# A change to a kernel

A Trainium2 kernel in Tile. Each change is traced through the code before it is run; then its result is given, and at the end why.

## The inputs

From the reference program:

~~~python
kernel_name = 'mk_gnn_preln_d1_gnn_r8_e1dc40'
_drawn_inputs = setup_inputs
def setup_inputs(seed: int=0):
    np.random.seed(seed)
    _w = jnp.asarray
    def _rec_inputs():
        import jax
        import jax.numpy as jnp
        _gk = jax.random.key(seed)
        x = -0.000202 + 1 * jax.random.normal(jax.random.fold_in(_gk, 1), (12500, 128), jnp.float32)
        src = jax.random.randint(jax.random.fold_in(_gk, 2), (200000,), 0, 12500, jnp.int32)
        dst = jax.random.randint(jax.random.fold_in(_gk, 3), (200000,), 0, 12500, jnp.int32)
        _o = jnp.argsort(dst, stable=True)
        src = src[_o]
        dst = dst[_o]
        edge_attr_128 = -8.16379e-05 + 0.999858 * jax.random.normal(jax.random.fold_in(_gk, 12), (200000, 128), jnp.float32)
        edge_weight = jax.random.uniform(jax.random.fold_in(_gk, 13), (200000,), jnp.float32, 0.0, 0.999998)
        return (x, src, dst, edge_attr_128, edge_weight)
    x, src, dst, edge_attr_128, edge_weight = _rec_inputs()
    def _L0_gnn_setup():
        import jax, jax.numpy as jnp
        import numpy as np
        N_NODES = 6250
        N_EDGES = 100000
        D = 128
        EPS = 1e-12
        key = jax.random.key(seed)
        ks = jax.random.split(key, 12)
        s = 1.0 / np.sqrt(D)
        return {'node_features': jax.random.normal(ks[0], (N_NODES, D), jnp.float32), 'edge_features': jax.random.normal(ks[1], (N_EDGES, D), jnp.float32), 'src': jax.random.randint(ks[2], (N_EDGES,), 0, N_NODES, jnp.int32), 'dst': jax.random.randint(ks[3], (N_EDGES,), 0, N_NODES, jnp.int32), 'edge_weight_raw': jax.random.uniform(ks[4], (N_EDGES,), jnp.float32), 'W_pool': jax.random.normal(ks[5], (D, D), jnp.float32) * s, 'b_pool': jnp.zeros((D,), jnp.float32), 'W1_self': jax.random.normal(ks[6], (D, D), jnp.float32) * s, 'W1_neigh': jax.random.normal(ks[7], (D, D), jnp.float32) * s, 'b1': jnp.zeros((D,), jnp.float32), 'W2_self': jax.random.normal(ks[8], (D, D), jnp.float32) * s, 'W2_neigh': jax.random.normal(ks[9], (D, D), jnp.float32) * s, 'b2': jnp.zeros((D,), jnp.float32)}
    _L0_gnn_all = _L0_gnn_setup()
    _L0_gnn_in = {k: v for k, v in _L0_gnn_all.items() if k in ('W_pool', 'b_pool', 'W1_self', 'W1_neigh', 'b1', 'W2_self', 'W2_neigh', 'b2')}
    del _L0_gnn_all
    return {'x': x, 'src': src, 'dst': dst, 'edge_attr_128': edge_attr_128, 'edge_weight': edge_weight, 'L0_gnn_W_pool': _L0_gnn_in['W_pool'], 'L0_gnn_b_pool': _L0_gnn_in['b_pool'], 'L0_gnn_W1_self': _L0_gnn_in['W1_self'], 'L0_gnn_W1_neigh': _L0_gnn_in['W1_neigh'], 'L0_gnn_b1': _L0_gnn_in['b1'], 'L0_gnn_W2_self': _L0_gnn_in['W2_self'], 'L0_gnn_W2_neigh': _L0_gnn_in['W2_neigh'], 'L0_gnn_b2': _L0_gnn_in['b2']}
def setup_inputs(seed=0):
    import zlib
    import numpy as np
    out = dict(_drawn_inputs(seed))
    spreads = {'L0_gnn_b_pool': (0.0, 0.8), 'L0_gnn_b1': (0.0, 0.8), 'L0_gnn_b2': (0.0, 0.1)}
    factors = {'edge_weight': 8.0, 'L0_gnn_W_pool': 8.0, 'L0_gnn_W1_neigh': 8.0, 'L0_gnn_W2_neigh': 8.0}
    for name, (base, spread) in spreads.items():
        noise = np.random.default_rng([zlib.crc32(name.encode()), seed]).standard_normal(out[name].shape)
        drawn = base * np.exp(spread * noise) if base else spread * noise
        out[name] = jnp.asarray(drawn.astype(out[name].dtype))
    for name, factor in factors.items():
        out[name] = (out[name] * factor).astype(out[name].dtype)
    return out
~~~

## The kernel

This version passes the check below. Parts that the changes do not touch are left out, as marked.

~~~python
from contextlib import ExitStack
import concourse.bass as bass
import concourse.tile as tile
from concourse import mybir
from concourse._compat import with_exitstack
F32 = mybir.dt.float32
BF16 = mybir.dt.bfloat16
I16 = mybir.dt.int16
I32 = mybir.dt.int32
U8 = mybir.dt.uint8
AF = mybir.ActivationFunctionType
OP = mybir.AluOpType
AX = mybir.AxisListType
PSUM = bass.MemoryType.PSUM
DRAM = bass.MemoryType.DRAM
P = 128
D = 128
G = 512
Q = 4
LW = 48
LAG = 4
NEG = -3.0e38
# ... lines 23 to 28 left out
FIRST = 17
RING = 8
LATE = 4
EARLY = 3
WIDE = 18
LESS = 3 * WIDE
MID = 14
LEAST = LESS + 4 * MID
TABLES_AT = (8320, 58688)
BURST = 16
HIGH = 1.0e30
KEPT = 4
# ... lines 41 to 43 left out
ADDED = PART_AT[-1] + PART
# ... lines 45 to 47 left out
def gnn_kernel(ctx, tc, x, src, dst, ew, w_pool, b_pool, w1s, w1n, b1, w2s, w2n, b2, out):
    nc = tc.nc
    N = x.shape[0]
    E = src.shape[0]
    HI = -(-N // P)
    NP = HI * P
    NF = N // P
    GF, TAIL = divmod(E, G)
    NG = GF + 1
    NT = -(-NG // P)
    RHO = N * G / E
    assert GF > LESS and NT == 4 and TAIL > 0 and TAIL % Q == 0 and E % SLOW_B == 0 and D == x.shape[1]
    const = ctx.enter_context(tc.tile_pool(name="const", bufs=1))
# ... lines 61 to 67 stand in the diff
    h0T, h1T = (a[:, :NP].rearrange("p (t n) -> p t n", n=P) for a in (one_way, other_way))
    agg1, agg2 = other_way, one_way
    turned_to = {"1s": one_way[:, :NP], "2s": other_way[:, :NP]}
# ... lines 71 to 76 stand in the diff
    bases = const.tile([1, NT * P], I32)
    unfit = const.tile([1, 1], I32)
    W = {name: const.tile([P, D], F32, name=f"w_{name}") for name in ("pool", "1s", "1n", "2s", "2n")}
    bp_all, b1_all, b2_all = (const.tile([P, D], F32, name=f"b_{i}") for i in range(3))
    ident = const.tile([P, P], F32)
    cols = const.tile([P, 2, LW], F32)
    both = ExitStack()
    rp = both.enter_context(tc.tile_pool(name="rows", bufs=1))
    gp = both.enter_context(tc.tile_pool(name="eg", bufs=1))
    prep = ExitStack()
    wk = prep.enter_context(tc.tile_pool(name="n0", bufs=2))
    ps = prep.enter_context(tc.tile_pool(name="n0p", bufs=2, space=PSUM))
    prep.enter_context(tc.manual_schedule())
    def node_groups():
        for t0 in range(0, HI, Q):
            yield t0, min(Q, HI - t0)
# ... lines 93 to 105 left out
    mid = ring[:RING] + ring[RING + 2:RING + 4] + ring[-NT:]
    assert len(ring) == WIDE and len(mid) == MID and FIRST < WIDE
    def buffer(g, wide):
        if not wide:
            return full[g % len(full)]
        if WIDE <= g < WIDE + 3:
            k = g - WIDE
            return (work(f"f{k}").rearrange("p (q d) -> p q d", d=D) if k < 2 else ewT[:, 1])
        h = g if g < WIDE else g - 3
        if h < LESS:
            return ring[h % WIDE]
        return mid[(h - LESS) % MID] if h < LEAST else full[(h - LEAST) % len(full)]
    dr = rp.tile([P, NT, G + 2], I32)
    er = rp.tile([P, NT, G], F32)
    sr = w2T.bitcast(I32).rearrange("p t q n -> p t (q n)")
    nc.vector.memset(sr[:, NT - 1, :], 0)
# ... lines 122 to 141 stand in the diff
    def runs(a, t0, n, q):
        return a[t0 * P:(t0 + n) * P, :].rearrange("(b p q) d -> p b (q d)", p=P, q=q)
    def in_runs(a, q):
        return a.rearrange("p (b q) d -> p b (q d)", q=q)
    def strided(a, t, n):
        t0 = t - t % n
        return a[:, t0 * P:(t0 + n) * P].rearrange("d (p q) -> d q p", q=n)[:, t % n, :]
    def load_x(t0, n):
        n = min(n, HI - t0)
# ... lines 151 to 166 left out
    bp_col = rp.tile([P, 1], F32)
# ... lines 168 to 175 left out
        for tl, b in ((b1_all, b1), (b2_all, b2)):
# ... lines 177 to 187 left out
    nc.gpsimd.iota(cols[:, 1, :], pattern=[[1, LW]], base=1, channel_multiplier=0,
                   allow_small_or_imprecise_dtypes=True)
    need = rp.tile([P, NT], F32)
    nc.gpsimd.iota(need, pattern=[[P, NT]], base=-LAG, channel_multiplier=1,
                   allow_small_or_imprecise_dtypes=True)
    nc.gpsimd.memset(agg1[:, NP:], 0.0)
    nc.vector.tensor_scalar(ident, diff, 0.0, None, op0=OP.is_equal)
    shift = {}
    for name, at in (("up", 1), ("up_wrap", 1 - P), ("down", -1), ("down_wrap", P - 1)):
        shift[name] = rp.tile([P, P], F32, name=f"shift_{name}")
        nc.vector.tensor_scalar(shift[name], diff, float(at), None, op0=OP.is_equal)
    nc.vector.tensor_scalar(need, need, RHO, None, op0=OP.mult)
    late_nodes = rp.tile([P, LATE], F32)
    nc.gpsimd.iota(late_nodes, pattern=[[P, LATE]], base=(HI - LATE) * P, channel_multiplier=1,
                   allow_small_or_imprecise_dtypes=True)
# ... lines 203 to 209 stand in the diff
    nc.vector.memset(ones_r, 1.0)
    def work(name, n=G, dtype=F32):
        return rp.tile([P, n], dtype, name=f"r_{name}")
    def columns(get, f, n):
        pt = get()
        for j in range(n):
            nc.tensor.transpose(pt[:, j, :], f[:, j * P:(j + 1) * P], ident)
        return pt[:, :n, :]
    def carried(get, a, t, near, wrap, step):
        pe = get()[:, 0, 0:1]
        nc.tensor.matmul(pe, shift[near], a[:, t + 1:t + 2], start=True, stop=False)
        nc.tensor.matmul(pe, shift[wrap], a[:, t + 1 + step:t + 2 + step], start=False, stop=True)
        return pe
    def backwards(a):
        return bass.AP(tensor=a.tensor, offset=a.offset + G - 1, ap=[list(a.ap[0]), [-1, G]])
    def pairs(a):
        return a.rearrange("p (c two) -> p c two", two=2)
    def beside(get, f):
# ... lines 228 to 235 stand in the diff
        nc.vector.tensor_copy(begin, cur[:, 0:1])
        less = work("real", 1)
        nc.vector.tensor_scalar(less, begin, 1.0, None, op0=OP.subtract)
        pn = beside(get, cur)
# ... lines 240 to 248 stand in the diff
        yield
        loc = work("f1")
        nc.vector.scalar_tensor_tensor(loc, pn, less, last, op0=OP.subtract, op1=OP.mult)
        yield
        pe = get()[0:1, 0, :]
        nc.tensor.matmul(pe, begin, ident, start=True, stop=True)
        yield
        nc.vector.tensor_copy(bases[0:1, t * P:(t + 1) * P], pe)
        pt = columns(get, er[:, t, :], Q)
        yield
        nc.scalar.activation(ewT[:, t], pt, AF.Copy)
        yield
        pw = beside(get, er[:, t, :])
        yield
        nc.vector.tensor_tensor_scan(pw, goes, pw, 0.0, op0=OP.mult, op1=OP.add)
        nc.vector.tensor_copy(sums[:, t + 1:t + 2], pw[:, G - 1:G])
        yield
        pe = carried(get, sums, t, "up", "up_wrap", -1)
        yield
        first = work("first", 1)
        nc.vector.tensor_copy(first, pe)
        yield
        pw = beside(get, er[:, t, :])
        yield
        nc.vector.tensor_tensor_scan(pw, goes, pw, first, op0=OP.mult, op1=OP.add)
        yield
        nc.vector.tensor_tensor(er[:, t, :], pw, last, OP.mult)
# ... lines 276 to 284 stand in the diff
        nc.vector.reciprocal(inv[:, :G // 4], inv[:, :G // 4])
        yield
        nc.scalar.activation(lastT[:, t], pt, AF.Copy)
        yield
        nc.vector.reciprocal(inv[:, G // 4:], inv[:, G // 4:])
        pt = columns(get, inv, Q // 2)
        yield
        nc.scalar.activation(invT[:, t], pt, AF.Copy)
    def edges2(get, t):
        before, cur, behind = (dr[:, t, i:i + G] for i in range(3))
        begin = work("first", 1)
        nc.vector.tensor_copy(begin, cur[:, 0:1])
        pn = beside(get, cur)
        yield
        goes = work("goes", dtype=BF16)
        nc.vector.tensor_tensor(goes, pn, before, OP.is_equal)
        yield
        last = work("last", dtype=BF16)
        nc.vector.tensor_tensor(last, pn, behind, OP.not_equal)
        yield
        loc = work("f1")
        nc.vector.tensor_scalar(loc, pn, begin, None, op0=OP.subtract)
        yield
        pt = columns(get, loc, Q)
# ... lines 309 to 313 left out
        nc.vector.tensor_tensor_scan(pc, goes, pc, 0.0, op0=OP.mult, op1=OP.add)
# ... lines 315 to 323 left out
        nc.vector.tensor_tensor_scan(pc, goes, pc, first, op0=OP.mult, op1=OP.add)
        yield
        fw = work("f0")
        nc.vector.scalar_tensor_tensor(fw, er[:, t, :], TINY, pc, op0=OP.max, op1=OP.mult)
        yield
        pr = get().rearrange("p q n -> p (q n)")
# ... lines 330 to 333 left out
    def edges3(get, t):
        cur, behind = (dr[:, t, i:i + G] for i in (1, 2))
        pn = beside(get, cur)
# ... lines 337 to 357 left out
        pt = columns(get, bw, Q)
        yield
        nc.vector.tensor_tensor(w2T[:, t], pt, ewT[:, t], OP.mult)
    def fitness(get, t):
        before, cur, behind = (dr[:, t, i:i + G] for i in range(3))
        begin = work("first", 1)
        nc.vector.tensor_copy(begin, cur[:, 0:1])
        pn = beside(get, cur)
        yield
        wrong = work("goes", dtype=BF16)
# ... lines 368 to 371 left out
        loc = work("f1")
        nc.vector.tensor_scalar(loc, pn, float(N - 1), begin, op0=OP.min, op1=OP.subtract)
        last = work("last", dtype=BF16)
# ... lines 375 to 377 left out
        for j, at in enumerate(PART_AT):
# ... lines 379 to 383 left out
        for j, at in enumerate(PART_AT):
            c = slice(j * P, (j + 1) * P)
            nc.vector.tensor_scalar(wrong[:, c], pn[:, c], begin, float(at), op0=OP.subtract, op1=OP.is_lt)
        yield
        early = work("early", 1)
        nc.vector.tensor_reduce(early, wrong, axis=AX.X, op=OP.max)
        yield
        one = work("one", 1)
        nc.vector.tensor_tensor(one, before[:, 0:1], behind[:, G - 1:G], OP.is_equal)
        real = work("real", 1)
        nc.vector.tensor_scalar(real, begin, float(PAST), None, op0=OP.is_lt)
        nc.vector.tensor_tensor(bad[:, t, 2:3], one, real, OP.mult)
        nc.vector.tensor_tensor(bad[:, t, 7:8], early, real, OP.mult)
        nc.vector.tensor_tensor(bad[:, t, 3:4], begin, need[:, t:t + 1], OP.is_lt)
        yield
        after = work("after", 1)
        nc.vector.tensor_scalar(after, behind[:, G - 1:G], float(N), begin, op0=OP.min, op1=OP.subtract)
        nc.vector.tensor_scalar(bad[:, t, 5:6], after, float(LW), None, op0=OP.is_gt)
# ... lines 402 to 410 stand in the diff
        pu = get()[0:1, 0, 0:1]
        nc.tensor.matmul(pu, all_bad, ones_f, start=True, stop=True)
        yield
        nc.vector.tensor_copy(unfit, pu)
    ones_f = rp.tile([P, 1], F32)
    nc.vector.memset(ones_f, 1.0)
    bias_kept = rp.tile([P, D], BF16)
    listed = rp.tile([P, P], I32)
    picked = rp.tile([P, 2, P], F32)
    eps = rp.tile([P, 1], F32)
    nc.vector.memset(eps, LN_EPS)
    def pq():
# ... lines 423 to 453 stand in the diff
        mv = rp.tile([P, Q, 2], F32, name="raw_mv", bufs=3)
        for q in range(Q):
            st = rp.tile([P, 6], F32, name="raw_st", bufs=2)
            nc.vector.bn_stats(st, gts[r][:, q, :])
            nc.vector.bn_aggr(mv[:, q, :], st)
        rstd = rp.tile([P, Q], F32, name="raw_rstd", bufs=3)
        nc.scalar.activation(rstd, mv[:, :, 1], AF.Sqrt, bias=eps)
        raws[r] = mv, rstd
    def raw_scale(r):
        mv, rstd = raws[r]
        nc.vector.reciprocal(rstd, rstd)
        off = rp.tile([P, Q], F32, name="raw_off", bufs=3)
        nc.vector.scalar_tensor_tensor(off, mv[:, :, 0], -1.0, rstd, op0=OP.mult, op1=OP.mult)
        raws[r] = off, rstd
    def raw_norm(r):
        off, rstd = raws.pop(r)
        for q in range(Q):
            nc.scalar.activation(gts[r][:, q, :], gts[r][:, q, :], AF.Relu, bias=off[:, q:q + 1],
                                 scale=rstd[:, q:q + 1])
    def raw_columns(get, r):
        pt = raws[r] = get()
        for q in range(Q):
            nc.tensor.transpose(pt[:, q, :], gts[r][:, q, :], ident)
    def raw_back(r):
# ... lines 478 to 485 stand in the diff
    groups = list(node_groups())
    offs, rstds, pts, pfs = ({} for _ in range(4))
    raw_chunks = [(r, j) for r in range(FIRST) for j in range(Q)]
    def split_bias():
        hi, mid = (wk.tile([P, D], BF16, name=f"b_{k}", bufs=1) for k in ("hi", "mid"))
        low, acc = (wk.tile([P, D], F32, name=f"b_{k}", bufs=1) for k in ("low", "acc"))
        nc.vector.tensor_copy(hi, bp_all)
        nc.vector.tensor_tensor(low, bp_all, hi, OP.subtract)
        nc.vector.tensor_copy(mid, low)
        nc.vector.tensor_tensor(low, low, mid, OP.subtract)
        nc.vector.tensor_scalar(acc, hi, ident[:, 0:1], None, op0=OP.mult)
        for k, part in ((1, mid), (2, low)):
            nc.vector.scalar_tensor_tensor(acc, part, ident[:, k:k + 1], acc, op0=OP.mult, op1=OP.add)
        rows = wk.tile([P, Q, D], BF16, name="b_rows", bufs=1)
# ... lines 500 to 515 stand in the diff
        t0, n = groups[g]
        pf = pfs.pop(g)
        fr = wk.tile([P, Q, D], F32, name="fr", bufs=3)
        if on_scalar:
            nc.scalar.activation(fr[:, :n, :], pf[:, :n, :], AF.Relu)
        else:
            nc.vector.tensor_scalar(fr[:, :n, :], pf[:, :n, :], 0.0, None, op0=OP.max)
        nc.sync.dma_start(runs(feat_d, t0, n, n), in_runs(fr[:, :n, :], n))
    for i in range(len(groups) + 3):
        at = [groups[i - k] if 0 <= i - k < len(groups) else None for k in range(3)]
        if at[1]:
            t0, n = at[1]
            rstd = rstds.pop(i - 1)
# ... lines 529 to 532 left out
            pt = pts[i - 1] = ps.tile([P, Q, P], F32, name="pt")
            for q in range(n):
                nc.scalar.activation(xn[:, q, :], xs[:, t0 + q, :], AF.Relu, bias=off[:, q:q + 1],
                                     scale=rstd[:, q:q + 1])
# ... lines 537 to 541 left out
        if at[0]:
# ... lines 543 to 551 left out
            nc.scalar.activation(rstd, mv[:, :, 1], AF.Sqrt, bias=eps)
            offs[i] = ps.tile([P, Q], F32, name="neg")
            nc.vector.tensor_scalar(offs[i], mv[:, :, 0], -1.0, None, op0=OP.mult)
        if at[2]:
            t0, n = at[2]
            rows = one_way[:, t0 * P:(t0 + n) * P].rearrange("d (p q) -> d q p", q=n)
            nc.scalar.activation(rows if n == Q else h0T[:, t0:t0 + n, :], pts.pop(i - 2)[:, :n, :], AF.Copy)
            pf = pfs[i - 2] = ps.tile([P, Q, D], F32, name="pf")
            nc.tensor.matmul(pf[:, :n, :], ones_r[0:3, :P], bias_rows[0:3, :n, :], start=True, stop=False)
            for q in range(n):
# ... lines 562 to 568 stand in the diff
        if i == 1:
            bias_rows = split_bias()
        if i < 2 or 5 <= i < 7 or 9 <= i < 21:
            next(source_steps, None)
        if i == 15:
            nc.vector.memset(agg1[:, :LW], 0.0)
        while raw_chunks and 1 <= i <= 17:
            r, j = raw_chunks[0]
            if r >= WIDE - NT and i < 15 or r > WIDE - 3 and i < 17 or i < 9 and len(raw_chunks) <= Q * FIRST - 3 * i:
                break
# ... lines 579 to 587 stand in the diff
            raw_scale(0)
            raw_norm(0)
            raw_columns(pq, 0)
# ... lines 591 to 597 stand in the diff
            raw_stats(k)
    for steps in (first_edges, rest, source_steps):
        for _ in steps:
# ... lines 601 to 618 stand in the diff
            self.engine, self.copy, self.ahead_of = engine, copy, ahead_of
            self.table, self.layer, self.at = table.bitcast(U8), layer, TABLES_AT[layer]
            self.lists, self.slot, self.j = lists, slot, j
            self.place, self.held, self.plan = {}, {}, {}
            self.order, self.ready, self.pending = [], set(), None
            while (g := first + int(len(self.place) * every)) < end:
                part = len(self.place) * every % 1 if even else 0
                self.place[g] = len(self.place) % 2
                begin = g - int(every) - lead
                steps = P // BURST
                assert begin >= 3
                for turn, step in ((begin - 2, self.load), *((g + k, step) for k, step in after)):
                    self.plan.setdefault(turn, []).append((step, g, 0))
                for k in range(steps):
                    turn = begin + int(k * every / steps + part)
# ... lines 634 to 637 left out
        def column(self, at):
            at = at.with_bounds(min_val=self.at, max_val=self.at + 4 * (N - 1), guaranteed_mod_val=0, out_of_modulus=4)
            return self.table[:, bass.ds(at - self.at, 4)].bitcast(F32)
        def load(self, g, _):
            row = self.layer * NT * P + g
# ... lines 643 to 694 left out
        nc.vector.tensor_reduce(signs, spare, axis=AX.X, op=OP.add)
# ... lines 696 to 699 left out
    def turns(wide, behind, least=0):
# ... lines 701 to 708 left out
    held = {}
# ... lines 710 to 718 left out
    own = {}
    def linear(ps, t, n, nT, self_w, neigh_w, bias=None):
        po = own.pop(t, None)
        if po is None:
            po = ps.tile([P, D], F32, name="pn")
# ... lines 724 to 726 left out
        nc.tensor.matmul(po, nT, W[neigh_w], start=False, stop=True)
# ... lines 728 to 731 left out
    def nodes1(wk, ps, t, nT, store=True):
# ... lines 733 to 758 left out
        ph = ps.tile([P, P], F32, name="pn")
# ... lines 760 to 770 left out
    def nodes2(wk, ps, t, n, nT, xr):
        po = linear(ps, t, n, nT, "2s", "2n", b2_all)
        yield
        (q, p, view), = rows_of(out, t, 1)
        if t % n == 0:
            together["o"] = wk.tile([P, n, D], F32, name=f"o{n}", bufs=2)
        all_o = together["o"]
        o, xr = all_o[:p, t % n, :], xr[:p, t % n, :]
        nc.vector.scalar_tensor_tensor(o, po[:p, :], 0.0, xr, op0=OP.max, op1=OP.add)
        if n == 1:
            nc.sync.dma_start(view, all_o[:p])
        elif t % n == n - 1:
            nc.sync.dma_start(runs(out, t + 1 - n, n, n), in_runs(all_o, n))
    def stages(steps):
        for _ in steps:
# ... lines 786 to 800 stand in the diff
                (0, mybir.EngineType.DVE, two_by_two, 1, 18, FIRST + 16),
                (1, mybir.EngineType.Activation, one_by_one, 3, 14, FIRST + 12)):
            def rows_of_chunk(g, j=j):
                return buffer(g, True)[:, j, :]
            def slot(g, k=k, rows_of_chunk=rows_of_chunk):
                return rows_of_chunk(g) if k else picked[:, bycol[0].place[g], :]
            def multiplied(g, _, k=k, slot=slot):
                product = products[g, k] = ps.tile([P, D], F32, name="pn")
                nc.tensor.matmul(product, (ones_r if k else minus_plus)[0:3, :P], bias_kept[0:3, :], start=True, stop=False)
                nc.tensor.matmul(product, slot(g), W["pool"], start=False, stop=True)
            def cut(g, _, k=k, rows_of_chunk=rows_of_chunk):
                nc.scalar.activation(rows_of_chunk(g), products.pop((g, k)), AF.Relu,
                                     **({} if k else {"scale": signs}))
            bycol.append(Columns(engine, copy, k == 0, one_way, 0, lists_of(k), slot,
                                 ((-2, multiplied), (-1, cut)), 2, j, every, first, NG - 1))
            bycol[k].multiplied, bycol[k].cut = multiplied, cut
# ... lines 817 to 823 stand in the diff
                st = nodes1(wk, ps, n, strided(agg1, n, wide1(n)))
                next(st)
                busy[i + 1, 1] = st
        def due(k):
            return i - k if 0 <= i - k < NG else None
        def window_copy(g):
            if g is not None:
                at = window_at(mybir.EngineType.Activation, g).with_bounds(
                    min_val=first_of(g), max_val=N - 1, guaranteed_mod_val=0, out_of_modulus=1)
                nc.scalar.activation(agg1[:, bass.ds(at, LW)], pas.pop(g), AF.Copy)
        def node_stage(k):
            if (i, k) in busy:
                st = busy.pop((i, k))
# ... lines 837 to 839 left out
        def pq():
            return ps.tile([P, Q, P], F32, name="pq", bufs=1)
        def pn():
            return ps.tile([P, Q, P], F32, name="pn")
        keep_rows(2, keep_tile())
        carry = NEG
        for i in range(max(turn) + 6):
            if i == FIRST:
                sign_tiles(picked[:, 0, :])
            if i == NG - 8:
                h_late = work("f0")
                early = [er[:, e].rearrange("p (q d) -> p q d", d=D) for e in range(EARLY)]
                nc.vector.memset(er[:, :EARLY], 0.0)
            if i >= NG:
                window_copy(due(5))
            node_stage(5)
            if i % KEPT == 0 and i and i + 2 < NG:
# ... lines 857 to 869 stand in the diff
                    raw_scale(i + 2)
# ... lines 871 to 923 stand in the diff
            if i < NG - 2:
# ... lines 925 to 956 stand in the diff
            for c in bycol:
                c.turn(i, c.load, c.fetch)
            for c in bycol:
                c.turn(i, c.multiplied)
        assert not busy
# ... lines 962 to 968 stand in the diff
        hit, iota = place[:, 0], place[:, 1]
        flip = ps.tile([P, 2, P], F32, bufs=1)
        for j, at in enumerate(PART_AT):
            nc.vector.tensor_copy(iota[:, j, :], cols[:, 0, at:at + PART])
        bycol = []
        for k, engine, copy, j, every, first in (
                (0, mybir.EngineType.DVE, two_by_two, 1, 8, 17),
                (1, mybir.EngineType.Activation, one_by_one, 2, 10, 18)):
            def slot(g, j=j):
                return buffer(g, False)[:, j, :]
            def turned(g, _, k=k, slot=slot):
                nc.tensor.transpose(flip[:, k], slot(g), ident)
            def back(g, _, k=k, slot=slot):
                by_scalar(slot(g), flip[:, k], **({} if k else {"scale": signs}))
            bycol.append(Columns(engine, copy, False if k else None, other_way, 1, lists_of(k), slot,
# ... lines 984 to 986 left out
        ss, pas, xrs = ({} for _ in range(3))
        def places(g):
            t, r, _, _ = edges_of(g)
            nc.vector.tensor_tensor(hit, iota, locT[:, t, :, r:r + 1].to_broadcast([P, Q, PART]), OP.is_equal)
        def weighted(g):
            t, r, _, _ = edges_of(g)
            ss[g] = wk.tile([P, Q, PART], F32, name="s")
            nc.vector.tensor_tensor(ss[g], hit, w2T[:, t, :, r:r + 1].to_broadcast([P, Q, PART]), OP.mult)
        def window_product(g):
            chunks = edges_of(g)[3]
            pas[g] = ps.tile([P, ADDED], F32, name="pa", bufs=3)
            gt, s = gts.pop(g), ss.pop(g)
# ... lines 999 to 1005 left out
        for e in range(EARLY):
            sbs.append(wk.tile([P, G], I32, name=f"sb{e}", bufs=1))
            nc.sync.dma_start(sbs[e], src[None, e * G:(e + 1) * G].to_broadcast([P, G]))
        def early_groups():
            for e in range(EARLY):
# ... lines 1011 to 1025 left out
                gts[e] = early[e]
                window_product(e)
                yield
                _, at = nc.values_load_multi_w_load_instructions(
                    bases[0:1, e:e + 1], [mybir.EngineType.DVE], min_val=0, max_val=N - 1,
                    skip_runtime_bounds_check_because="destinations of edges are nodes, as the gathers have it")
                window_add(e, at[0])
                yield
        turn = turns(wide2, 3, 2 * EARLY * (Q + 6))
        late = None
        first_groups = early_groups()
        for i in range(max(turn) + 2):
# ... lines 1038 to 1044 stand in the diff
            if EARLY <= i < NG:
                weighted(i)
            if i + 4 in turn:
                n = turn[i + 4]
                if n % wide2(n) == 0:
                    xr = x_rows(wk, n, wide2(n), 2)
                xrs[n] = xr
            if late is not None:
                stages(late)
                late = None
            bycol[0].ahead()
            bycol[0].fetch_one(i)
            if i in turn:
                n = turn[i]
                late = nodes2(wk, ps, n, wide2(n), strided(agg2, n, wide2(n)), xrs.pop(n))
# ... lines 1060 to 1065 left out
            if i == NG - 1:
                for n in (HI - 2, HI - 1):
                    own[n] = flip[:, 0] if n % 2 else ps.tile([P, Q, D], F32, name="pl", bufs=1)[:, 0]
# ... lines 1069 to 1095 left out
    with tc.If(flag > 0):
        with tc.tile_pool(name="gt", bufs=1) as tp, tc.tile_pool(name="gw", bufs=2) as wk, \
                tc.tile_pool(name="gp", bufs=2, space=PSUM) as ps:
            acc, flat = other_way[:, :NP], one_way[:, :NP]
# ... lines 1100 to 1120 left out
            bp_col = tp.tile([P, 1], F32)
            nc.sync.dma_start(bp_col, b_pool[:, None])
            for t in range(HI):
# ... lines 1124 to 1135 left out
                pt = ps.tile([P, P], F32)
                nc.tensor.transpose(pt, xr, ident)
                nc.scalar.activation(h0T[:, t, :], pt, AF.Relu)
            for t0, n in node_groups():
                pf = ps.tile([P, Q * P], F32)
# ... lines 1141 to 1158 left out
            def add(s, d, w):
# ... lines 1160 to 1166 left out
def build(inputs):
# ... lines 1168 to 1172 left out
    for name in _INS:
        a = np.ascontiguousarray(inputs[name])
        arrays[f"in_{name}"] = a
        args.append(nc.dram_tensor(f"in_{name}", a.shape, mybir.dt.from_np(a.dtype),
                                   kind="ExternalInput").ap())
    args.append(nc.dram_tensor("out", inputs["x"].shape, F32, kind="ExternalOutput").ap())
# ... lines 1179 to 1185 left out
~~~

## The check

Each version is built for the chip and then run in the instruction-level simulator with its race detector on. The run must end, and the outputs must be finite and agree with the reference within bounds. A version can fail by a data race, a semaphore race, a deadlock, NaN or inf, wrong values, a read of memory that it has not written, or a refusal by the build. The simulator fills memory that was never written with NaN and refuses most reads of bytes that still belong to an earlier tile. Tile gives a tile its slot at its first write; tiles of one tag take their slots in the order in which the code first writes them, while other ready work may be reordered; a deadlock over slots is found when the kernel is built. The race detector takes semaphore waits and drains, with what follows from them, as order. Queue order serves between TensorE's matmuls and transposes, except in the row-tile case below; on another engine it does not order a compute instruction's write after an earlier compute instruction's read, whatever the distance. It also counts as data races, when nothing orders them, two engines on one PSUM bank and 32-partition quadrant, reads included; two matmuls from different row tiles of one tiling mode into one bank and quadrant; and two Pool instructions in which different Q7 cores both read or both write the same 16 partitions, the cores being counted from each operand's start partition. A wait on an engine's compute instruction covers its earlier compute instructions. Most reads of SBUF or PSUM bytes last written under another tensor's name are refused, padding included.

## Change 1, to the kernel above

~~~diff
--- before.py
+++ after.py
@@ -61,7 +61,7 @@
     dram = ctx.enter_context(tc.tile_pool(name="dram", bufs=1, space=DRAM))
     feat_d = dram.tile([NP, D], F32, name="feat_d")
     h_d = dram.tile([NP, D], F32, name="h_d")
-    keep_d = dram.tile([NT * P, G], BF16, name="keep_d")
+    keep_d = dram.tile([NT * P, 2 * P], BF16, name="keep_d")
     s_d = dram.tile([2, NP], F32, name="s_d")
     at_d = dram.tile([2 * NT * P, G], I32, name="at_d")
     one_way, other_way = (const.tile([P, NP + LW], F32, name=f"way_{i}") for i in range(2))
@@ -71,6 +71,8 @@
     srcT = const.tile([P, NT, Q, P], I32)
     ewT = const.tile([P, NT, Q, P], F32)
     w2T = const.tile([P, NT, Q, P], F32)
+    lane_w = [const.tile([P, 2 * Q - 1, P], F32, name="lane_w0")]
+    later_src = ewT.bitcast(I32)
     locT = const.tile([P, NT, Q, P], BF16)
     lastT = const.tile([P, NT, Q // 2, P], F32)
     invT = const.tile([P, NT, Q // 2, P], F32)
@@ -122,20 +124,21 @@
     nc.vector.memset(dr[:, NT - 1, :], PAST)
     nc.vector.memset(dr[0:1, 0, 0:1], -1)
     nc.vector.memset(er[:, NT - 1, :], 0.0)
-    def load_edges(eng, a, tl, lead, t):
+    def load_edges(eng, a, tl, lead, t, to=None):
+        to = t if to is None else to
         o, k, row = t * P * G, min(P, GF - t * P), 0
         if lead and t == 0:
-            eng.dma_start(tl[0:1, 0, 1:], a[None, 0:G + 1])
+            eng.dma_start(tl[0:1, to, 1:], a[None, 0:G + 1])
             row, o, k = 1, G, k - 1
         for n in (k // 16 * 16, k % 16):
             if n > 0:
                 eng.dma_start(
-                    tl[row:row + n, t, :],
+                    tl[row:row + n, to, :],
                     bass.AP(tensor=a.tensor, offset=a.offset + o - lead, ap=[[G, n], [1, G + 2 * lead]]))
             o, row = o + n * G, row + n
         if t == NT - 1:
             r = GF % P
-            eng.dma_start(tl[r:r + 1, t, :TAIL + lead], a[None, E - TAIL - lead:E])
+            eng.dma_start(tl[r:r + 1, to, :TAIL + lead], a[None, E - TAIL - lead:E])
     xs = agg1[:, :NP].rearrange("p (t d) -> p t d", d=D)
     if NF < HI:
         nc.vector.memset(xs[:, NF:, :], 0.0)
@@ -203,7 +206,7 @@
     sums = rp.tile([P, NT + 2], F32)
     counts = rp.tile([P, NT + 2], F32)
     heads = rp.tile([P, NT + 2], F32)
-    bad = rp.tile([P, NT, 8], F32)
+    bad = rp.tile([P, NT, 9], F32)
     for tl in (sums, counts, heads):
         nc.vector.memset(tl, 0.0)
     ones_r = rp.tile([P, G], BF16)
@@ -228,8 +231,11 @@
         pt = get().rearrange("p q n -> p (q n)")
         nc.scalar.activation(pt, f, AF.Copy)
         return pt
-    def at_pairs(out, f, op):
-        nc.vector.tensor_reduce(out, pairs(f), axis=AX.X, op=op)
+    def lanes(a):
+        return a.rearrange("p (l q) -> p q l", q=Q)
+    def at_pieces(out, f, op):
+        nc.vector.tensor_reduce(out[:, :P], f.rearrange("p (l q) -> p l q", q=Q)[:, :, :Q - 1], axis=AX.X, op=op)
+        nc.vector.tensor_copy(out[:, P:], lanes(f)[:, Q - 1, :])
     def edges1(get, t):
         before, cur, behind = (dr[:, t, i:i + G] for i in range(3))
         begin = work("first", 1)
@@ -240,9 +246,34 @@
         yield
         goes = work("goes", dtype=BF16)
         nc.vector.tensor_tensor(goes, pn, before, OP.is_equal)
-        keep = work("keep", dtype=BF16)
-        nc.vector.tensor_scalar(keep, goes, 1.0, -NEG, op0=OP.subtract, op1=OP.mult)
+        pos = work("pos", dtype=BF16).rearrange("p (q l) -> p q l", q=Q)
+        nc.vector.memset(pos[:, 0, :], 1.0)
+        nc.vector.tensor_copy(pos[:, 1, :], lanes(goes)[:, 1, :])
+        nc.vector.tensor_tensor(pos[:, 2, :], pos[:, 1, :], lanes(goes)[:, 2, :], OP.mult)
+        yield
+        nc.vector.tensor_tensor(pos[:, 3, :], pos[:, 2, :], lanes(goes)[:, 3, :], OP.mult)
+        keep = work("keep", 2 * P, BF16)
+        for k, flags in enumerate((lanes(goes)[:, 0, :], pos[:, 3, :])):
+            nc.vector.tensor_scalar(pairs(keep)[:, :, k], flags, 1.0, -NEG, op0=OP.subtract, op1=OP.mult)
         nc.sync.dma_start(keep_d[t * P:(t + 1) * P, :], keep)
+        yield
+        flat = work("f0")
+        fw = flat.rearrange("p (q l) -> p q l", q=Q)
+        nc.vector.tensor_tensor(fw, lanes(er[:, t, :]), pos, OP.mult)
+        pt = columns(get, flat, Q)
+        yield
+        nc.scalar.activation(lane_w[t][:, :Q, :], pt, AF.Copy)
+        rest_w = work("f1").rearrange("p (q l) -> p q l", q=Q)
+        nc.vector.tensor_tensor(rest_w[:, :2, :], lanes(er[:, t, :])[:, 1:3, :], fw[:, 1:3, :], OP.subtract)
+        nc.vector.tensor_copy(rest_w[:, 2, :], lanes(er[:, t, :])[:, 3, :])
+        yield
+        pt = columns(get, rest_w.rearrange("p q l -> p (q l)"), Q - 1)
+        yield
+        nc.scalar.activation(lane_w[t][:, Q:, :], pt, AF.Copy)
+        least = work("least", 1)
+        nc.vector.tensor_reduce(least, er[:, t, :], axis=AX.X, op=OP.min)
+        nc.vector.tensor_scalar(bad[:, t, 8:9], least, 0.0, None, op0=OP.is_lt)
+        pn = beside(get, cur)
         yield
         last = work("last", dtype=BF16)
         nc.vector.tensor_tensor(last, pn, behind, OP.not_equal)
@@ -276,9 +307,9 @@
         yield
         fw = work("f0")
         two, inv = fw[:, :G // 2], fw[:, G // 2:]
-        at_pairs(two, loc, OP.max)
-        yield
-        at_pairs(inv, er[:, t, :], OP.add)
+        at_pieces(two, loc, OP.max)
+        yield
+        at_pieces(inv, er[:, t, :], OP.add)
         pt = columns(get, two, Q // 2)
         yield
         nc.vector.tensor_scalar(inv, inv, TINY, None, op0=OP.max)
@@ -402,9 +433,24 @@
         nc.vector.tensor_tensor(after, begin, before[:, 0:1], OP.subtract)
         nc.vector.tensor_scalar(bad[:, t, 6:7], after, float(LW), None, op0=OP.is_gt)
         yield
-        at_pairs(loc[:, :G // 2], last, OP.min)
-        yield
-        nc.vector.tensor_reduce(bad[:, t, 4:5], loc[:, :G // 2], axis=AX.X, op=OP.max)
+        nc.vector.tensor_reduce(loc[:, :P], last.rearrange("p (l q) -> p l q", q=Q)[:, :, :Q - 1], axis=AX.X,
+                                op=OP.add)
+        yield
+        nc.vector.tensor_scalar(wrong[:, :P], loc[:, :P], 1.5, None, op0=OP.is_gt)
+        nc.vector.tensor_reduce(bad[:, t, 4:5], wrong[:, :P], axis=AX.X, op=OP.max)
+    def edges4(get, t):
+        again = work("f0").bitcast(I32)
+        if t == NT - 1:
+            nc.vector.memset(again, 0)
+        load_edges(nc.sync, src, again[:, None, :], 0, t, 0)
+        yield
+        yield
+        f = work("f1")
+        nc.vector.tensor_copy(f, again)
+        yield
+        pt = columns(get, f, Q)
+        yield
+        nc.scalar.activation(later_src[:, t], pt, AF.Copy)
     def verdict(get):
         all_bad = work("first", 1)
         nc.vector.tensor_reduce(all_bad, bad, axis=AX.XY, op=OP.max)
@@ -423,31 +469,40 @@
         return ps.tile([P, Q, P], F32, name="pq")
     def sources():
         for t in range(NT):
-            f = wk.tile([P, G], F32, name="sf")
-            nc.vector.tensor_copy(f, sr[:, t, :])
+            f = wk.tile([P, G], F32, name="sf", bufs=1)
+            nc.vector.tensor_copy(f.rearrange("p (q l) -> p q l", q=Q), lanes(sr[:, t, :]))
             pt = columns(pq, f, Q)
             yield
             nc.scalar.activation(srcT[:, t], pt, AF.Copy)
             for layer, (size, at) in enumerate(((4, TABLES_AT[0]), (4, TABLES_AT[1]))):
                 row = (layer * NT + t) * P
                 place = wk.tile([P, G], I32, name="sa")
-                nc.vector.tensor_scalar(place, sr[:, t, :], float(size), float(at), op0=OP.mult, op1=OP.add)
+                laid, order = ((place, sr[:, t, :]) if layer else
+                               (place.rearrange("p (q l) -> p q l", q=Q), lanes(sr[:, t, :])))
+                nc.vector.tensor_scalar(laid, order, float(size), float(at), op0=OP.mult, op1=OP.add)
                 nc.sync.dma_start(at_d[row:row + P, :], place)
                 yield
             yield
     def edges_of(g):
         ne = G if g < GF else TAIL
         return *divmod(g, P), ne, [(j, min(P, ne - j * P)) for j in range(-(-ne // P))]
+    def lanes_of(g):
+        t, r, ne, _ = edges_of(g)
+        return t, r, ne // Q
     def gather(gt, table_d, g, only=None, last=None, besides=()):
         t, r, ne, chunks = edges_of(g)
+        listed_src = later_src
+        if table_d is not later_table:
+            listed_src, chunks = srcT, [(j, ne // Q) for j in range(Q)]
         limit = {} if last is None else dict(bounds_check=last, oob_is_err=False)
         for j, k in chunks if only is None else chunks[only:only + 1]:
             if any(c.j == j and c.takes(g) for c in besides):
                 continue
             nc.gpsimd.indirect_dma_start(
-                out=gt[:k, j, :], out_offset=None, in_=table_d[:, :],
-                in_offset=bass.IndirectOffsetOnAxis(ap=srcT[:k, t, j, r:r + 1], axis=0), **limit)
+                out=gt[:k, j, :], out_offset=None, in_=(h_d[:last + 1] if last is not None else table_d)[:, :],
+                in_offset=bass.IndirectOffsetOnAxis(ap=listed_src[:k, t, j, r:r + 1], axis=0), **limit)
         return gt
+    later_table = h_d
     gts = {}
     raws = {}
     def raw_stats(r):
@@ -478,8 +533,12 @@
         nc.scalar.activation(gts[r], raws.pop(r), AF.Copy)
     def raw_product(get, r):
         pf = raws[r] = get()
-        nc.tensor.matmul(pf.rearrange("p q n -> p (q n)"), W["pool"],
-                         gts[r].rearrange("p q n -> p (q n)"), start=True, stop=True)
+        nc.tensor.matmul(pf, ones_r[0:3, :P], bias_kept[0:3, None, :].to_broadcast([3, Q, D]), start=True,
+                         stop=False)
+        for q in range(Q):
+            nc.tensor.matmul(pf[:, q, :], gts[r][:, q, :], W["pool"], start=False, stop=q == Q - 1)
+    def raw_rows(r):
+        nc.scalar.activation(gts[r], raws.pop(r), AF.Relu)
     first_edges = edges1(pq, 0)
     source_steps = sources()
     rest = load_rest()
@@ -500,16 +559,12 @@
         nc.vector.tensor_copy(rows, acc[:, None, :].to_broadcast([P, Q, D]))
         nc.vector.tensor_copy(bias_kept, acc)
         return rows
-    ws, kts = {}, {}
-    def weight_rows(g, w):
-        n = edges_of(g)[2]
-        ws[g] = w
-        nc.sync.dma_start(w[:, :n], ew[None, g * G:g * G + n].to_broadcast([P, n]))
+    kts = {}
     def keep_rows(g, kt):
         n = min(kt.shape[1], NG - g)
         rows = keep_d[g:g + n, :]
         nc.sync.dma_start(kt[:, :n, :], bass.AP(tensor=rows.tensor, offset=rows.offset,
-                                                ap=[[0, P], [G, n], [1, G]]))
+                                                ap=[[0, P], [2 * P, n], [1, 2 * P]]))
         for k in range(n):
             kts[g + k] = kt[:, k, :]
     def clip(g, on_scalar):
@@ -562,7 +617,7 @@
                 nc.tensor.matmul(pf[:, q, :], rows[:, q, :], W["pool"], start=False, stop=q == n - 1)
         if len(groups) - 2 <= i - 3 < len(groups):
             clip(i - 3, i % 4 == 3)
-        if 2 <= i < 22:
+        for _ in range((2 <= i < 24) + (10 <= i < 22)):
             next(first_edges, None)
         if i >= 6:
             next(rest, None)
@@ -579,9 +634,7 @@
             gts[r] = gather(buffer(r, True), x, r, only=j)
             raw_chunks.pop(0)
         if i == len(groups) - 1:
-            w_first, kt_first = (rp.tile([P, G], F32, name=f"r_f{k}") for k in range(2))
-            kt_first = kt_first.bitcast(BF16).rearrange("p (two n) -> p two n", two=2)
-            weight_rows(0, w_first)
+            kt_first = work("f0").bitcast(BF16)[:, :G].rearrange("p (two n) -> p two n", two=2)
             keep_rows(0, kt_first)
         k = i - len(groups)
         if k == 1:
@@ -591,7 +644,7 @@
         if k == 2:
             raw_back(0)
             raw_product(pq, 0)
-            nc.scalar.activation(gts[0], raws.pop(0), AF.Relu, bias=bp_col)
+            raw_rows(0)
             raw_scale(1)
             raw_norm(1)
         if 0 <= k < 3:
@@ -601,18 +654,19 @@
             pass
     prep.close()
     def background():
-        for t in range(1, NT):
-            yield P * t - 2 * KEPT, edges1, t
+        yield FIRST, P - 2 * KEPT, edges1, 1
         for t in range(NT):
-            yield NG, edges2, t
+            yield FIRST, NG, fitness, t
+        yield LEAST + 5, NG, edges2, 0
+        for t in range(2, NT):
+            yield P * (t - 1), P * t - 2 * KEPT, edges1, t
+            yield P * (t - 1), NG, edges2, t - 1
+        yield FIRST, NG, edges2, NT - 1
         for t in reversed(range(NT)):
-            yield NG, edges3, t
+            yield FIRST, NG, edges3, t
         for t in range(NT):
-            yield NG, fitness, t
-        yield NG, lambda get, t: verdict(get), 0
-    def pairs_of(g):
-        t, r, ne, _ = edges_of(g)
-        return t, r, ne, [(j, min(P, ne // 2 - j * P)) for j in range(-(-ne // (2 * P)))]
+            yield FIRST, NG, edges4, t
+        yield FIRST, NG, lambda get, t: verdict(get), 0
     class Columns:
         def __init__(self, engine, copy, ahead_of, table, layer, lists, slot, after, lead, j, every, first, end,
                      even=False):
@@ -786,15 +840,20 @@
             pass
     with tc.manual_schedule(), tc.tile_pool(name="ew", bufs=3) as wk, \
             tc.tile_pool(name="ep", bufs=3, space=PSUM) as ps:
-        jobs = [(due, job(lambda: ps.tile([P, Q, P], F32, name="pq", bufs=1), t)) for due, job, t in background()]
+        lane_w.append(wk.tile([P, 2 * Q - 1, P], F32, name="lane_w1", bufs=1))
+        lane_w += lane_w
+        jobs = [(begin, due, job(lambda: ps.tile([P, Q, P], F32, name="pq", bufs=1), t))
+                for begin, due, job, t in background()]
         def side_step():
             while jobs:
-                due, steps = jobs[0]
+                begin, due, steps = jobs[0]
+                if i < begin:
+                    break
                 if next(steps, jobs) is jobs:
                     jobs.pop(0)
                 elif i < due:
                     break
-        pms, scs, sels, prs, rws, pas = ({} for _ in range(6))
+        pieces, pms, scs, sels, prs, rws, pas = ({} for _ in range(7))
         products = {}
         bycol = []
         for k, engine, copy, j, every, first in (
@@ -817,7 +876,7 @@
         turn = turns(wide1, 6)
         busy = {}
         def keep_tile():
-            return wk.tile([P, KEPT, G], BF16, name="kt", bufs=2)
+            return wk.tile([P, KEPT, 2 * P], BF16, name="kt", bufs=2)
         def begin_node():
             if i in turn:
                 n = turn[i]
@@ -857,13 +916,9 @@
                 keep_rows(i + 2, keep_tile())
             if FIRST <= i < NG:
                 gts[i] = gather(buffer(i, True), feat_d, i, besides=bycol)
-            if i + 1 < NG:
-                weight_rows(i + 1, wk.tile([P, G], F32, name="gs"))
-            if i < NG:
-                pms[i] = ps.tile([P, G], F32, name="pm", bufs=2)
             if i < FIRST:
                 if i > 0:
-                    nc.scalar.activation(pms[i], raws.pop(i).rearrange("p q n -> p (q n)"), AF.Relu, bias=bp_col)
+                    raw_rows(i)
                 if i + 1 < FIRST:
                     raw_columns(pn, i + 1)
                 if i + 2 < FIRST:
@@ -871,53 +926,41 @@
                     raw_norm(i + 2)
                 if i + 1 < FIRST:
                     raw_back(i + 1)
-            elif i < NG:
-                gt = gts.pop(i)
-                for j, k in edges_of(i)[3]:
-                    nc.tensor.transpose(pms[i][:, j * P:j * P + k], gt[:k, j, :], ident[:k, :k])
             if NG - 2 <= i < NG:
                 window_copy(due(5))
             g = due(3)
             if g is not None:
-                t, r, ne, chunks = pairs_of(g)
-                rws[g] = wk.tile([P, Q // 2, D], F32, name="rows", bufs=2)
+                t, r, k = lanes_of(g)
+                rws[g] = wk.tile([P, 2, D], F32, name="rows", bufs=2)
                 pr = prs.pop(g)
-                for j, k in (((slice(0, Q // 2), P),) if ne == G else chunks):
-                    nc.scalar.activation(rws[g][:k, j, :], pr[:k, j, :], AF.Copy)
+                for c in range(2):
+                    nc.scalar.activation(rws[g][:k, c, :], pr[:k, c, :], AF.Copy, scale=invT[:k, t, c, r:r + 1])
             g = due(1)
             if g is not None:
-                ne = edges_of(g)[2]
-                kt, pm = kts.pop(g), pms.pop(g)
-                nc.vector.tensor_tensor_scan(pm[:, :ne], kt[:, :ne], pm[:, :ne], carry,
+                t, r, k = lanes_of(g)
+                sc = scs[g] = wk.tile([P, 2 * P], F32, name="sc", bufs=3)
+                nc.vector.tensor_tensor_scan(sc[:, :2 * k], kts.pop(g)[:, :2 * k], pms.pop(g)[:, :2 * k], carry,
                                              op0=OP.add, op1=OP.max)
+                carry = sc[:, 2 * k - 1:2 * k]
                 bycol[0].ahead()
-            picks = []
-            if due(3) is not None:
-                t, r, _, chunks = pairs_of(due(3))
-                sel = sels[due(3)] = wk.tile([P, Q // 2, LW], F32, name="sel")
-                picks = [(sel[:k, j, :], k, t, j, r) for j, k in chunks]
-            def pick():
-                if picks:
-                    part, k, t, j, r = picks.pop(0)
-                    nc.vector.tensor_scalar(part, cols[:k, 1, :], lastT[:k, t, j, r:r + 1],
-                                            invT[:k, t, j, r:r + 1], op0=OP.is_equal, op1=OP.mult)
-            pick()
+            g = due(3)
             if g is not None:
-                if g + 1 < NG:
-                    carry = wk.tile([P, 1], F32, name="carry")
-                    nc.vector.tensor_copy(carry, pm[:, ne - 1:ne])
-                sc = scs[g] = wk.tile([P, G // 2], F32, name="sc", bufs=2)
-                two = pm[:, :ne].rearrange("p (c two) -> p c two", two=2)
-                new = kt[:, :ne].bitcast(I16).rearrange("p (c two) -> p c two", two=2)
-                nc.vector.tensor_copy(sc[:, :ne // 2], two[:, :, 1])
-            pick()
-            if g is not None:
-                nc.vector.copy_predicated(sc[:, :ne // 2], new[:, :, 1], two[:, :, 0])
+                t, r, k = lanes_of(g)
+                sel = sels[g] = wk.tile([P, 2, LW], F32, name="sel")
+                nc.vector.tensor_tensor(sel[:k], cols[:k, 1:2, :].to_broadcast([k, 2, LW]),
+                                        lastT[:k, t, :, r:r + 1].to_broadcast([k, 2, LW]), OP.is_equal)
             if i < NG:
-                n = edges_of(i)[2]
-                rows = pms[i] if i else gts[i].rearrange("p q n -> p (q n)")
-                nc.vector.tensor_tensor(pms[i][:, :n], rows[:, :n], ws.pop(i)[:, :n], OP.mult)
-                gts.pop(i, None)
+                t, r, k = lanes_of(i)
+                gt = gts.pop(i)
+                ab = pieces[i] = wk.tile([P, 2, P], F32, name="ab", bufs=2)
+                started = [False, False]
+                for c, j, piece in ((0, 0, 0), (4, 1, 1), (1, 1, 0), (5, 2, 1), (2, 2, 0), (6, 3, 1), (3, 3, 0)):
+                    to, w = ab[:k, piece, :], lane_w[t][:k, c, r:r + 1]
+                    if started[piece]:
+                        nc.vector.scalar_tensor_tensor(to, gt[:k, j, :], w, to, op0=OP.mult, op1=OP.max)
+                    else:
+                        nc.vector.tensor_scalar(to, gt[:k, j, :], w, None, op0=OP.mult)
+                    started[piece] = True
             node_stage(1)
             node_stage(3)
             node_stage(4)
@@ -925,32 +968,37 @@
                 begin_node()
             g = due(2)
             if g is not None:
-                prs[g] = ps.tile([P, Q // 2, D], F32, name="pr", bufs=2)
-                sc = scs.pop(g)
-                for j, k in pairs_of(g)[3]:
-                    nc.tensor.transpose(prs[g][:k, j, :], sc[:, j * P:j * P + k], ident)
+                prs[g] = ps.tile([P, 2, D], F32, name="pr", bufs=2)
+                sc, k = scs.pop(g), lanes_of(g)[2]
+                for c in range(2):
+                    nc.tensor.transpose(prs[g][:k, c, :], pairs(sc)[:, :k, c], ident)
             if i < NG - 2:
                 window_copy(due(5))
             g = due(4)
             if g is not None:
-                chunks = pairs_of(g)[3]
+                k = lanes_of(g)[2]
                 pas[g] = ps.tile([P, D], F32, name="pn")[:, :LW]
                 rows, sel = rws.pop(g), sels.pop(g)
-                for j, k in chunks:
-                    nc.tensor.matmul(pas[g], rows[:k, j, :], sel[:k, j, :], start=j == 0,
-                                     stop=j == len(chunks) - 1)
+                for c in range(2):
+                    nc.tensor.matmul(pas[g], rows[:k, c, :], sel[:k, c, :], start=c == 0, stop=c == 1)
             if i >= NG - 2:
                 begin_node()
             n = HI - 2 + i - NG
             if n in (HI - 2, HI - 1) and turn.get(i + 5) == n:
-                own[n] = ps.tile([P, G], F32, name="pm", bufs=2)[:, :D]
+                own[n] = ps.tile([P, 2 * P], F32, name="pm", bufs=2)[:, :D]
                 linear_own(own[n], n, "1s")
             node_stage(2)
+            if i < NG:
+                k = lanes_of(i)[2]
+                pm = pms[i] = ps.tile([P, 2 * P], F32, name="pm", bufs=2)
+                ab = pieces.pop(i)
+                for c in range(2):
+                    nc.tensor.transpose(pairs(pm)[:, :k, c], ab[:k, c, :], ident[:k, :k])
             if i + 1 < FIRST:
                 raw_product(pq, i + 1)
             if i + 3 < FIRST:
                 raw_stats(i + 3)
-            if i >= FIRST and i % 3:
+            if i >= FIRST:
                 side_step()
             for c in bycol:
                 c.turn(i, c.cut)
@@ -962,7 +1010,7 @@
         i = NG
         side_step()
         for e in range(EARLY):
-            gather(early[e], h_d[:(HI - LATE) * P], e, last=(HI - LATE) * P - 1)
+            gather(early[e], later_table, e, last=(HI - LATE) * P - 1)
     with tc.manual_schedule(), tc.tile_pool(name="ew2", bufs=3) as wk, \
             tc.tile_pool(name="ep2", bufs=2, space=PSUM) as ps:
         place = ps.tile([P, 2, Q, PART], F32, bufs=1)
@@ -1038,7 +1086,7 @@
             for c in bycol:
                 c.turn(i, c.load)
             if EARLY <= i < NG:
-                gts[i] = gather(buffer(i, False), h_d, i, besides=bycol)
+                gts[i] = gather(buffer(i, False), later_table, i, besides=bycol)
                 places(i)
             bycol[0].ahead()
             bycol[0].fetch_one(i)
~~~

### Trace

1. Hunks in order.
- keep_d narrows to [512, 256].
- lane_w0 is added in const, [P,7,128] F32 (3584 bytes). later_src is ewT bitcast to I32.
- load_edges gains `to`.
- bad grows to 9 columns.
- lanes and at_pieces replace at_pairs.
- edges1 gains pos, a 256-wide keep, lane weights, a least test and a second beside.
- Fitness column 4 changes. edges4 is new.
- sources and srcT go to lane order. gather gets two index tables.
- raw_product builds row layout; raw_rows is new.
- weight_rows is gone; kt_first sits in f0.
- background gets begin turns.
- The pass-1 body uses ab, pm [P,256], sc (3 slots), rows and sel. Pass 2 names later_table.

2. Sizes: E=200000 and G=512 give GF=390, TAIL=320, NG=391, NT=4, HI=98, 25 node groups. Lane l holds edges 4l..4l+3, and the tail has k=80.

3. Do the index and weight layouts agree? `f.rearrange(... q l)` receives `lanes(sr)`, so srcT[l,t,q,r] is the source of edge 4l+q. The gather fills `gt[:k, j, :]` with k=ne//Q. lane_w[t][l,c,r] comes from columns of fw for c 0..3 and of rest_w for c 4..6. The fourth rest_w block is unwritten, but `columns(get, ..., Q - 1)` reads only three. Layout agrees, and the column lists for layer 0 are laid the same way; layer 1 stays in plain order.

4. Is the two-piece max right? pos is 1, goes1, goes1·goes2 and so on, so piece 0 holds the leading run. Piece 1 gets w1−fw1, w2−fw2 and the full w3. With one run in the lane, piece 1 is max(0,0,w3·f3), harmless because features have passed Relu and negative weights set `bad[:, t, 8:9]`. Two boundaries among the first three edges give a sum above 1.5 and set column 4, sending the run to the fallback.

5. Scan. keep holds (goes0−1)·3e38 at even places and (pos3−1)·3e38 at odd ones. pm is filled through `pairs(pm)[:, :k, c]`, so order is lane, piece. The second transpose's start clears bits of the bank, not data, as the Trainium skill's PSUM page states, and the output is fp32, so stepped words are whole. At the tail 160 columns are written and 160 scanned. `carry = sc[:, 2*k-1:2*k]` is read one turn later; sc has 3 slots and its slot returns at g+4, after the transposes at g+2.

6. Selection. lastT piece 0 is the maximum over edges 0..2 of local index+1 or 0; piece 1 is edge 3. er times last summed over three edges holds at most one entry on fit inputs. Zero never equals cols 1..48. New: rows are scaled by invT before the zero selector, so an unselected row is multiplied by 1/TINY. Could that be inf, then inf·0? Values are of order 1e3, so TINY would have to lie below about 1e-35. Its line is left out; no printed line shows an overflow.

7. Does edges1(0) finish before kt_first takes f0 at i=24? edges1 has 24 yields, so 25 calls. Calls are 8 for i=2..9 and then two per turn, reaching 25 at i=18. Finished. kts[0] and kts[1] are read at i=1 and 2; the next f0 writer is group 18's gather.

8. Groups 18, 19 and 20 use f0, f1 and ewT[:,1]. Background edges1(1) takes step 1 at i=17, f0 at i=20, f1 at i=21 and ewT[:,1] at i=28. Each gather is consumed by the vector ops in its own turn, so all three are done.

9. lane_w reuse: `lane_w += lane_w` gives 0,1,0,1. edges1(2) begins at i≥128 after group 127's multiplication in the same loop; edges1(3) at i≥256. Does edges1(2) reach the head of the queue before 248? edges1(1) ends at 41; the fitness jobs, roughly 50 steps, end near 90; edges2(0), which begins at 115, near 132; edges1(2) near 156. Group 256's weights and the keep load at i=252 are in time.

10. `er[:, :EARLY]` is cleared and h_late takes f0 at i=383. Are later jobs clear of both? edges1(3) occupies 256..279. edges2(2) and edges2(3), about 15 steps each, reach about 310. Four edges3 at up to 12 reach about 358. edges4 has 4 yields, 16 in all, near 374, and the verdict follows. Some yields are on omitted lines, but the estimate stays below 383 with several turns spare.

11. edges4 writes ewT only after every edges3 has read it. At t=3 `again` is zeroed, rows 0..5 and row 6's 320 values are loaded, and the rest stays 0. The early gathers follow `i = NG; side_step()`, which forces all jobs, so every later_src entry is written first.

12. Raw groups: pf starts with the bias product over all 512 columns, one bank, then four matmuls add. raw_product(i+1) ends turn i and raw_rows reads it in turn i+1. The last pq use is at i=16, and side steps take pq from 17. In edges1 pn is fetched again after the intervening get calls, so the single pq slot is not held by a stale reader.

13. PSUM: pq 1, pn 3, pm 2, pr 2 make 8 banks. own at NG and NG+1 takes pm slots whose scans were issued at NG−1 and NG. The operands are legal: each vector op has at most one PSUM tensor, and bf16 goes only to SBUF.

14. Space: prep changes by +3584+1024−512−2048 plus small pieces. Pass 1: +3584+1024−512+3584−6144−4096+1024+2048, about +0.5 KiB. Pass 2 grows about 4 KiB. The totals cannot be formed from printed lines.

15. Weighing: no certain fault appears. The riskiest new access is the overwrite of lane_w0 by edges1(2), closed by `if i < begin: break` with begin 128. Residual doubts are the pass-2 space, TINY and the slack before 383. The forecast is a pass.

Verdict before the run: it passes the check (chance of passing: 77 in 100).

### Result

The version passed the check.

## Why change 1 passed

A near version deadlocked:

~~~text
DeadlockException: Deadlock detected!
Tile r_f0_1498 (needed by I-1499, InstDMACopy from kernel.py::565) is waiting for a slot of tag 'r_f0' (without tag= or offset=, a tile's tag is its name) of pool 'rows' (bufs=1); all of that tag's slots are held by r_f0_1380.
Tile fr_1572 (needed by I-1573, InstActivation from kernel.py::574) is waiting for a slot of tag 'fr' (without tag= or offset=, a tile's tag is its name) of pool 'n0' (bufs=3); all of that tag's slots are held by fr_1509, fr_1534, fr_1542.
If the tiles on a line above must be live at the same time, raise bufs= for their tag or give some of them another tag.
  line 1231, in kernel: nc, arrays = build(inputs)
[cut]
~~~

From that version to this one:

~~~diff
--- before.py
+++ after.py
@@ -274,4 +274,5 @@
         nc.vector.tensor_reduce(least, er[:, t, :], axis=AX.X, op=OP.min)
         nc.vector.tensor_scalar(bad[:, t, 8:9], least, 0.0, None, op0=OP.is_lt)
+        pn = beside(get, cur)
         yield
         last = work("last", dtype=BF16)
@@ -617,5 +618,5 @@
         if len(groups) - 2 <= i - 3 < len(groups):
             clip(i - 3, i % 4 == 3)
-        if 2 <= i < 22:
+        for _ in range((2 <= i < 24) + (10 <= i < 22)):
             next(first_edges, None)
         if i >= 6:
~~~

`kt_first = work("f0")` is requested at i=24, while tag `r_f0` has one slot and `edges1(0)` also uses it, for `flat` and then `fw`.

`edges1` has 24 yields and needs 25 calls. The near version's `if 2 <= i < 22` gives 20, and call 20 first writes `fw`. Its remaining readers, `columns(get, two, Q // 2)` and the `inv` steps, are traced only in the drain loop after the main loop. The keep load then waits for a slot whose release lies behind it. This matches `r_f0_1498` (InstDMACopy) waiting on `r_f0_1380`; that 1380 is `fw` is likely, by this count. The `fr` line follows likely because the stores that free `fr` queue on `nc.sync` behind that load.

Here `for _ in range((2 <= i < 24) + (10 <= i < 22))` allows 34 calls: 8 by i=9, 24 by i=17, the 25th at i=18. `fw` has all its readers before i=24. The rule is Tile's slot order, from the message.

The second `pn = beside(get, cur)` keeps `pn` from being held across two other `get` calls, which matters with `bufs=1` in the first edge pass. The printed message does not show that fault; each edit alone was not run.

The trace in hindsight. The forecast was right. Step 7 decided it: 25 calls, done at i=18, before `kt_first` at i=24; the count holds. Step 12 rightly closed the stale `pn`. The last step names `lane_w0` as riskiest, whereas the near version broke on `f0`.

Step 10 is false in "`edges1(3) occupies 256..279`": 25 calls from 256 end at 280. The slack before 383 survives.

Steps 9 and 10 estimate job lengths partly from left-out yields, step 6 rests on the unseen `TINY`, and step 14 leaves the totals open. The result settles the build's space and, for the checked inputs, the values and the simulator's schedule; it settles nothing about the chip.

To carry over. When a tile is moved onto a one-slot tag shared with a generator stepped from a loop, count the generator's yields against the calls made before the new request. Under `manual_schedule`, where an instruction that waits holds up everything written after it on its engine, trace every reader of the earlier tile before it, or give one of the two another tag.
